# A change to a kernel

A Trainium2 kernel in raw Bass. Each change is traced through the code before it is run; then its result is given, and at the end why.

## The kernel

This version passes the check below. Parts that the changes do not touch are left out, as marked.

~~~python
from contextlib import ExitStack
import concourse.bass as bass
from concourse import mybir
ALU = mybir.AluOpType
ACT = mybir.ActivationFunctionType
F32 = mybir.dt.float32
I32 = mybir.dt.int32
U32 = mybir.dt.uint32
F16 = mybir.dt.float16
BF16 = mybir.dt.bfloat16
AX = mybir.AxisListType.X
P = 128
# ... lines 13 to 60 left out
def gnn(nc, x, src, dst, edge_attr, W1f, b1f, W2f, b2f, W1b, b1b, W2b, b2b, W1n, b1n, W2n, b2n, out):
    N, D = x.shape
    E = src.shape[0]
    DE = edge_attr.shape[1]
    H = W1f.shape[1]
    CE = P * U
    NCH = -(-E // CE)
    NCH += NCH % 2
    TILES = NCH * U
    PADS = NCH * CE - E
    TAILT, TAILP = divmod(E - (NCH - 1) * CE, P)
    assert 0 < E - (NCH - 1) * CE and TAILP
    WB = 4
    WIN = WB * P
    GB = 16
    SLACK = 12
    BIG = float(1 << 20)
# ... lines 78 to 83 stand in the diff
    SPARE_ROWS = 16
    RING = HALF + SPARE_ROWS
    BITS = 16
    V = 6
    PACK = 512 // V
    PACK_BANKS = -(-CTILES // PACK)
    SCRATCH = 32
    NT = -(-(N + P + PADS) // (P * 8)) * P * 8
    NQ = P * Q
    NN = N // NQ
    TAILN = (N - NN * NQ) // Q
    assert NN % 4 == 0 and TAILN * Q + NN * NQ == N and 0 < TAILN < P
    F = 2 * D + DE
    W0 = D + 1
    ZW = 528
    assert 2 * W0 * (NT // P) % ZW == 0 and ZW >= NT // P // NCH * 2 * D
    def dram(name, shape, dt):
# ... lines 101 to 103 left out
    means = [dram("means1", [NT, D], F32), dram("means2", [NT, D], F32), dram("y_rows", [NT, D], F32)]
# ... lines 105 to 119 left out
    with ExitStack() as ctx:
        scope = [ctx]
        def sb(name, shape, dt=F32):
            return ctx.enter_context(nc.sbuf_tensor(name, shape, dt))
        def sem(name):
            return scope[-1].enter_context(nc.semaphore(name))
        bank = [ctx.enter_context(nc.psum_tensor(f"bank{i}", [P, 512], F32)) for i in range(8)]
        ident = sb("ident", [P, P])
        before = sb("before", [P, U, P])
        trash = sb("trash", [P, 1])
        half = sb("half", [P, U])
        pad_row = sb("pad_row", [1, PADS], I32)
        zeros = sb("zeros", [P, ZW])
        col = [sb("src_col", [P, NCH, U], I32), sb("dst_col", [P, NCH, U], I32)]
        get = [sb("src_get", [P, NCH, U], I32), sb("dst_get", [P, NCH, U], I32)]
        get_row = sb("src_get_row", [P, NCH, U], I32)
        put_row = sb("src_put_row", [P, NCH, U], I32)
        trash_row = sb("trash_row", [P, 1])
        put_dst = sb("put_dst", [P, NCH, U], I32)
        rden = sb("rden", [P, NCH, U])
        eps = sb("eps", [P, 1])
        ones = sb("ones", [1, P])
        w1e = sb("w1e", [P, 2 * H])
        get_c = sb("get_c", [P, CTILES], I32)
        w2e = sb("w2e", [2 * H, 2 * D])
        w1n = sb("w1n", [4 * D, 2 * H])
        w2n = sb("w2n", [2 * H, 2 * D])
        b1e = sb("b1e", [2 * H, 1])
        b1nn = sb("b1nn", [2 * H, 1])
        b2e = sb("b2e", [1, 2 * D])
        b2nn = sb("b2nn", [P, Q, D])
        node_sums = sb("node_sums", [P, NBLK + SPAN, D])
        base_row = sb("base_row", [P, TILES], I32)
        hot_at = sb("hot_at", [P, NCH, U])
        steps = sb("steps", [P, WIN], F16)
        flag = sb("flag", [1, 1], I32)
        inactive = sb("inactive", [P, TILES])
        eps0 = sb("eps0", [P, 1])
        SRC, DST = 0, 1
        STORES = 4
        GATHERS = 8
        LATE = 8
        HALO = 16
        WH = CE + 2 * HALO
        assert BPT == 2 and WB * D == P and GB == 16
        def by_block(t, g, rows):
            return t[0:rows // P * P, :].rearrange("(b p) d -> p b d", p=P)[:, bass.ds(g * GB, GB), :]
        def by_run(t, g):
            return t[bass.ds(g * (GB * P), GB * P), :].rearrange("(p b) d -> p (b d)", p=P)
        def last_group(t, buf, store):
            full, rest = divmod(N - (NG - 1) * GB * P, P)
            at = (NG - 1) * GB * P
            whole = t[at:at + full * P, :].rearrange("(b p) d -> p b d", p=P)
            pairs = [(buf[:, 0:full, :], whole), (buf[0:rest, full:full + 1, :], t[at + full * P:N, :].unsqueeze(1))]
            return [(d, s) for s, d in pairs] if store else pairs
        def window_bases(c, eng):
            return nc.values_load_multi_w_load_instructions(
                base_row[0:1, bass.ds(c * U, U)], engines=[eng.engine], min_val=0, max_val=NBLK,
                skip_runtime_bounds_check_because="a base is an id below NT, over 128")[1]
        def front():
            with ExitStack() as lctx:
                def tmp(name, shape, dt=F32):
                    return lctx.enter_context(nc.sbuf_tensor(name, shape, dt))
                def pair(name, shape, dt=F32):
                    return [tmp(f"{name}{h}", shape, dt) for h in range(2)]
                scratch = node_sums[:, SCRATCH:, :].rearrange("p b d -> p (b d)")
                taken = [0]
                def carve(shape, dt=F32, size=4):
# ... lines 188 to 191 left out
                    assert taken[0] <= (NBLK + SPAN - SCRATCH) * D
# ... lines 193 to 224 left out
                lane_p, slot_no2 = carve([P, 1]), carve([P, TILES])
                lower, ones16, zeros16 = carve([P, P], BF16, 2), carve([P, P], BF16, 2), carve([P, P], BF16, 2)
                win_c, has_c, deg_c, share_c = (carve([P, CTILES]) for _ in range(4))
                neg_lane_no2 = carve([P, 1])
                taken[0] = 0
                chosen = [carve([P, U, WORDS]) for _ in range(2)]
                vals = carve([P, TILES, V], BF16, 2)
                pick = [carve([P, U, CW * P], BF16, 2) for _ in range(2)]
                packed = carve([P, CTILES, V])
                pick_far = [carve([P, CW * P]) for _ in range(2)]
                assert taken[0] <= nat_words
                FIRST = 5
                first_ids = tmp("first_ids", [P, FIRST * U], I32)
                into = tmp("into", [P, TILES, WB])
                into_c = tmp("into_c", [P, CTILES, WC])
                lane_at, lane_c_at = tmp("lane_at", [P, TILES]), tmp("lane_c_at", [P, CTILES])
                lane_no, one = tmp("lane_no", [P, P]), tmp("one", [P, 1])
                eps16 = tmp("eps16", [P, 1])
                off = tmp("off", [P, U, P])
                lanes, spread = pair("lanes", [P, U, P]), pair("spread", [P, U * WB * D])
                late = [tmp(f"late{q}", [P, CW, D]) for q in range(LATE)]
                x_in, x1_in, y_out = pair("x_in", [P, GB, D]), pair("x1_in", [P, GB, D]), pair("y_out", [P, GB, D])
                z, sq = tmp("z", [P, GB, D]), tmp("sq", [P, GB, D])
                src_rows += [t[:, :, :].rearrange("p b d -> p (b d)").bitcast(F16).rearrange("p (c e) -> p c e", c=2)
                             for t in x_in]
                ring = [tmp(f"ring{q}", [P, U, D]) for q in range(HALF)]
                ring += [t[:, U * q:U * q + U, :] for t in (*y_out, z, sq) for q in range(GB // U)]
                assert len(ring) == RING
                avg, var, rs, inv = (tmp(n, [P, GB]) for n in ("avg", "var", "rs", "inv"))
                def fsem(name):
                    handle = nc.alloc_semaphore(name="front_" + name)
                    front_sems.append(handle)
                    return handle
                (consts_ready, loaded, drawn, ids_in, pads_in, pad_written, emptied, halo_in, turned, ids_out, base_in,
                 ich, counted, nat_ready, runs_ready, bad_ready, place_ready, get_ready) = (fsem(n) for n in (
                     "consts_ready", "loaded", "drawn", "ids_in", "pads_in", "pad_written", "emptied", "halo_in",
                     "turned", "ids_out", "base_in", "ids_chain", "counted", "nat_ready", "runs_ready", "bad_ready",
                     "place_ready", "get_ready"))
                (dst_hot_ready, dst_hot_too, marked, table_ready, off_ready, src_hot_ready, src_hot_too, looked, chosen_ready, act_ready, ranked,
                 pick_ready, packed_ready, list_ready, lanes_off) = (
                     fsem(n) for n in (
# ... lines 266 to 283 left out
                def last_group_of(c):
                    return min((2 * U * c + SLACK + SPAN - 1) // GB, NG)
                def stores_of(q):
                    return len(range(q, NG, STORES))
                def group_of(g):
                    return node_sums[:, g * GB:min((g + 1) * GB, NBLK + SPAN), :]
                def tiles_of(k):
                    return CW if k else U
                def landed(n):
# ... lines 293 to 295 left out
                    return gathered[q], 16 * (sum(tiles_of(j) * whole for j in range(k)) + tiles_of(k) * (c // GATHERS + 1))
                def added_by(k, chunks):
                    return chunks + (k - 1) * NCH + U * NCH if k else U * chunks
                def early(c):
                    return ring[c // 2][:, CW * (c % 2):CW * (c % 2) + CW, :]
# ... lines 301 to 308 left out
                with nc.Block() as block:
                    @block.gpsimd
                    def _(pool):
# ... lines 312 to 326 left out
                        numbers(steps[:, :], [[1, WIN]])
# ... lines 328 to 338 left out
                        for n in range(NCH):
# ... lines 340 to 346 left out
                            for u in range(U):
                                pool.indirect_dma_start(
                                    ring[n % RING][:, u, :], None, x,
                                    bass.IndirectOffsetOnAxis((get[SRC][:, n, u:u + 1] if n >= FIRST else
                                                               first_ids[:, n * U + u:n * U + u + 1]).bitcast(U32), 0)
                                ).then_inc(gathered[n % GATHERS], 16)
                        pool.wait_ge(list_ready, 1)
                        pool.wait_ge(spread_ready, NCH)
                        for n in range(NCH, 3 * NCH):
                            k, c = divmod(n, NCH)
                            if c == 0:
                                for j in range(STORES):
                                    pool.wait_ge(stored[j], 16 * k * stores_of(j))
                            if c >= GATHERS:
                                pool.wait_ge(*landed(n - GATHERS))
                            if k == 2 and c >= LATE:
                                pool.wait_ge(spread_ready, n - LATE + 1)
# ... lines 364 to 371 stand in the diff
                        v = nc.vector
                        count = [0]
                        def step(ins):
                            count[0] += 1
                            ins.then_inc(ich, 1)
                            dve.wait_ge(ich, count[0])
                        v.memset(near[:, 0:HALO], -1).then_inc(emptied, 1)
                        v.memset(near[:, CE + HALO:], -1).then_inc(emptied, 1)
                        v.memset(zeros[:, :], 0.0)
                        for t in (w1e, w2e, w1n, w2n):
                            v.memset(t[:, :], 0.0).then_inc(emptied, 1)
# ... lines 383 to 388 stand in the diff
                        v.memset(zeros16, 0.0)
                        step(v.memset(ones_col, 1.0))
                        dve.wait_ge(ids_in, 16 * 4)
                        dve.wait_ge(pads_in, 32)
                        for k in (SRC, DST):
                            v.tensor_scalar(nat_f[k], nat[k], 0.0, None, ALU.add).then_inc(nat_ready, 1)
                        firsts = nat[DST].rearrange("q (a j) -> q a j", a=U)[:, :, 0:1]
                        assert P == 1 << 7
                        step(v.tensor_scalar(base_nat.unsqueeze(2), firsts, 7, None, ALU.arith_shift_right))
                        dve.wait_ge(consts_ready, 3)
                        step(v.scalar_tensor_tensor(out=base_near, in0=due, scalar=float(-SLACK), in1=base_nat,
                                                    op0=ALU.add, op1=ALU.max))
                        v.scalar_tensor_tensor(out=base_ok, in0=due, scalar=float(SLACK), in1=base_near,
                                               op0=ALU.add, op1=ALU.min).then_inc(nat_ready, 1)
                        for k in (SRC, DST):
                            dve.wait_ge(turned, k + 1)
                            for a in range(U):
# ... lines 406 to 443 left out
                        def rows_of(out, ids):
                            assert P == 128 and GB == 16
                            at = tuple(slice(0, m) for m in out.shape)
                            lo7, lo11, part = (t[at] for t in (blocks, groups, row_part))
                            step(v.tensor_scalar(lo7, ids, 7, None, ALU.arith_shift_right))
                            step(v.tensor_scalar(lo11, ids, 11, None, ALU.arith_shift_right))
                            step(v.tensor_scalar(part, ids, float(GB), None, ALU.mult))
                            step(v.scalar_tensor_tensor(out=part, in0=lo7, scalar=float(1 - GB * P), in1=part,
                                                        op0=ALU.mult, op1=ALU.add))
                            step(v.scalar_tensor_tensor(out=out, in0=lo11, scalar=float(GB * P - GB), in1=part,
# ... lines 454 to 471 left out
                        v.tensor_scalar(place, hot_at[:, :, :], -1.0, float(WIN), ALU.max, ALU.min).then_inc(place_ready, 1)
# ... lines 473 to 567 left out
                        for c in range(NCH):
                            h = c % 2
                            hold(dve, packed_ready, c - 1)
                            for u in range(U - (h == 0)):
                                w = P if u == 0 else CW * P
# ... lines 573 to 584 left out
                        step(v.scalar_tensor_tensor(out=has_c, in0=packed[:, :, 2], scalar=float(P), in1=packed[:, :, 1],
                                                    op0=ALU.mult, op1=ALU.add))
                        step(v.scalar_tensor_tensor(out=get_c[:, :], in0=has_c, scalar=float(P), in1=packed[:, :, 0],
                                                    op0=ALU.mult, op1=ALU.add))
                        step(v.tensor_scalar(deg_c, packed[:, :, 5], 1.0, None, ALU.max))
                        v.tensor_scalar(has_c, packed[:, :, 5], 0.0, None, ALU.is_gt)
                        step(v.reciprocal(share_c, deg_c))
                        step(v.tensor_tensor(out=share_c, in0=share_c, in1=has_c, op=ALU.mult))
                        rel_c, near_c = (t.rearrange("p (c j) -> p c j", j=CW) for t in (packed[:, :, 4], win_c))
                        for j in range(CW):
                            ins = v.tensor_scalar(near_c[:, :, j], rel_c[:, :, j], float(-NEXT * j), None, ALU.add)
                        step(ins)
                        for m in range(WC):
                            ins = v.scalar_tensor_tensor(out=into_c[:, :, m], in0=win_c, scalar=float(m), in1=share_c,
                                                         op0=ALU.is_equal, op1=ALU.mult)
                        step(v.tensor_tensor(out=win_c, in0=win_c, in1=has_c, op=ALU.mult))
                        v.tensor_reduce(top[:, 0:1], hot, AX, ALU.max)
# ... lines 602 to 608 stand in the diff
                        dve.wait_ge(counted, 1)
                        v.tensor_scalar(flag[:, :], bank[3][0:1, 0:1], 0.0, None, ALU.is_equal).then_inc(list_ready, 1)
                        def products(n):
                            k, c = divmod(n, NCH)
                            h = n % 2
                            dve.wait_ge(*landed(n))
                            rows = (ring[c % RING][:, :, :], early(c), late[c % LATE][:, :, :])[k]
                            t, w, weights = (CW, WC, into_c) if k else (U, WB, into)
                            hold(dve, summed, n - 1)
                            if k == 0:
                                v.tensor_scalar(lanes[h][:, U - 1, :], steps[:, 0:P], -2.0,
                                                lane_at[:, c * U + U - 1:c * U + U], ALU.mult, ALU.is_equal)
                            v.tensor_tensor(out=spread[h][:, :].rearrange("p (t w d) -> p t w d", t=t, w=w),
                                            in0=rows.unsqueeze(2).broadcast_to([P, t, w, D]),
                                            in1=weights[:, c * t:(c + 1) * t, :].unsqueeze(3).broadcast_to([P, t, w, D]),
                                            op=ALU.mult).then_inc(spread_ready, 1)
                        def adds(n):
                            k, c = divmod(n, NCH)
                            t, w = (1, SPAN) if k else (U, WB)
                            if k == 0:
                                dve.wait_ge(emptied_sums, last_group_of(c) + 1)
                            bases = nc.values_load_multi_w_load_instructions(
                                base_row[0:1, c * U:c * U + t], engines=[nc.vector.engine], min_val=0, max_val=NBLK,
                                skip_runtime_bounds_check_because="a base is bounded in its row")[1]
                            dve.wait_ge(summed, n + 1)
                            for u in range(t):
                                hold(dve, added, added_by(k, c) + u)
                                o = node_sums[:, bass.ds(bases[u], w), :]
# ... lines 637 to 693 left out
                    def _(pe):
# ... lines 695 to 744 left out
                        for c in range(NCH):
# ... lines 746 to 748 left out
                            for j in range(CW):
                                b, t = divmod(c * CW + j, PACK)
                                for u in range(j, U):
                                    ins = nc.tensor.matmul(bank[4 + b][:, t * V:(t + 1) * V],
                                                           pick[c % 2][:, u, j * P:(j + 1) * P], vals[:, c * U + u, :],
                                                           start=(u == j), stop=(u == U - 1))
                            ins.then_inc(packed_ready, 1)
                        pe.wait_ge(bad_ready, 1)
                        nc.tensor.matmul(bank[3][0:1, 0:1], bad, ones_col, start=True, stop=False)
                        nc.tensor.matmul(bank[3][0:1, 0:1], order_any, ones_col[0:NCH, :], start=False, stop=True
                                         ).then_inc(counted, 1)
                        for n in range(3 * NCH):
                            h, k = n % 2, n // NCH
                            t, w = (CW, WC * D) if k else (U, WB * D)
                            pe.wait_ge(lanes_ready, n + 1)
                            pe.wait_ge(spread_ready, n + 1)
                            hold(pe, added, added_by(*divmod(n - 1, NCH)) if n > 1 else 0)
# ... lines 766 to 775 stand in the diff
                                                           spread[h][:, u * w:(u + 1) * w], start=True, stop=True)
                            ins.then_inc(summed, 1)
                    @block.sync
                    def _(sp):
                        whole = (NCH - 1) * CE
                        for k, ids in ((SRC, src), (DST, dst)):
                            sp.dma_start(nat[k][0:NCH - 1, :], ids[0:whole].rearrange("(c e) -> c e", e=CE)
                                         ).then_inc(ids_in, 16)
                            sp.dma_start(nat[k][NCH - 1:NCH, 0:E - whole], ids[whole:E].unsqueeze(0)).then_inc(ids_in, 16)
                        sp.wait_ge(drawn, 1)
                        for k in (SRC, DST):
                            sp.dma_start(nat[k][NCH - 1:NCH, E - whole:], pad_row[:, :]).then_inc(pads_in, 16)
                        sp.wait_ge(ids_in, 64)
                        sp.wait_ge(pads_in, 32)
                        for k in (DST, SRC):
                            sp.dma_start(pad_ids[k].rearrange("(c e) -> c e", c=NCH), nat[k]).then_inc(pad_written, 16)
                        sp.wait_ge(nat_ready, 3)
                        sp.dma_start(base_dram.rearrange("(q a) -> q a", a=U), base_ok).then_inc(ids_out, 16)
# ... lines 794 to 826 left out
                        def load_x(g):
                            hold(sp, blended, g - 1)
                            sp.dma_start(x1_in[g % 2][:, :, :].rearrange("p b d -> p (b d)"), by_run(means[0], g)
# ... lines 830 to 835 left out
                        for k in range(2):
                            for g in range(NG):
# ... lines 838 to 847 left out
                                sp.dma_start(by_run(means[k], g), group_of(g).rearrange("p b d -> p (b d)")
                                             ).then_inc(stored[g % STORES], 16)
                                sp.dma_start(backward[k][bass.ds(g * (GB * P), GB * P), :].rearrange(
                                    "(p r) d -> p (r d)", p=P), zeros[:, 0:GB * D]).then_inc(zeroed, 16)
                        load_x(NG - 1)
                        for g in range(NG):
                            h = g % 2
                            sp.wait_ge(y_ready, g + 1)
                            sp.dma_start(by_run(means[2], g), y_out[h][:, :, :].rearrange("p b d -> p (b d)")
# ... lines 857 to 866 left out
                    def _(act):
# ... lines 868 to 911 left out
                        for c in range(0, NCH, 2):
                            i = c // 2
                            hold(act, pick_too, i - 1)
                            nc.scalar.activation(pick_far[i % 2], steps[:, 0:CW * P], ACT.Square,
# ... lines 916 to 924 left out
                        def lane_hots(n):
                            k, c = divmod(n, NCH)
                            h = n % 2
                            w, t, at = (CW, CW, lane_c_at) if k else (U, U - 1, lane_at)
# ... lines 929 to 935 left out
                            nc.scalar.activation(lanes[h][:, 0:t, :], off[:, 0:t, :], ACT.Relu, bias=one[:, 0:1],
# ... lines 937 to 963 left out
                        nc.scalar.copy(group_of(NG), zeros[:, 0:SPAN * D].rearrange("p (b d) -> p b d", d=D)
# ... lines 965 to 981 left out
        def get_col(k, c):
            return col[k][:, bass.ds(c, 1), :].rearrange("p a u -> p (a u)").unsqueeze(2)
        def layer(k):
# ... lines 985 to 992 left out
            with ExitStack() as lctx:
# ... lines 994 to 1012 left out
                with nc.Block() as block:
                    @block.sync
                    def _(sp):
# ... lines 1016 to 1018 left out
                        def body(c, h, j):
                            hold(sp, same_ready, c - 1)
                            sp.dma_start(rows[h][:, :], row_of[DST][bass.ds(c, 1), :].broadcast_to([P, CE])
                                         ).then_inc(rows_in[h], 16)
                            sp.dma_start(nxt[bass.ds(c * (per * P), per * P), :].rearrange("(p r) d -> p (r d)", p=P),
# ... lines 1024 to 1029 left out
                    def _(dve):
# ... lines 1031 to 1034 left out
                        def stage_get(c, h):
                            nc.vector.tensor_scalar(ix_get[h][:, :], get[SRC][:, bass.ds(c, 1), :].squeeze(1), 0.0,
                                                    None, ALU.add).then_inc(get_ready, 1)
                        def body(c, h, j):
# ... lines 1039 to 1048 left out
                            if k == 0:
# ... lines 1050 to 1053 left out
                                ids = col[DST][:, bass.ds(c, 1), :].squeeze(1)
# ... lines 1055 to 1060 left out
                                chain.step(nc.vector.tensor_scalar(put_dst[:, bass.ds(c, 1), :].squeeze(1), t1[:, :],
                                                                   2.0, None, ALU.mult))
                            else:
# ... lines 1064 to 1067 left out
                                r = rden[:, bass.ds(c, 1), :].squeeze(1)
# ... lines 1069 to 1084 left out
                            nc.vector.tensor_tensor(out=ix_put[h][:, :], in0=put_dst[:, bass.ds(c, 1), :].squeeze(1),
# ... lines 1086 to 1088 left out
                    def _(pool):
                        if k == 0:
                            pool.wait_ge(ones_set, 2)
                        def body(s, h, j, gather=True, scatter=True):
# ... lines 1093 to 1098 left out
                            for u in range(U):
                                if gather:
                                    pool.indirect_dma_start(
                                        got[h][:, u, 0:w_in], None, source,
                                        bass.IndirectOffsetOnAxis(ix_get[h][:, u:u + 1].bitcast(U32), 0)
                                    ).then_inc(gathered[h], 16)
                                if scatter:
                                    pool_hold(pool, scattered[u % 2], 16 * ((U // 2) * (s - 2) + u // 2))
                                    pool.indirect_dma_start(
                                        halves, bass.IndirectOffsetOnAxis(ix_put[h][:, u:u + 1].bitcast(U32), 0),
# ... lines 1109 to 1145 left out
        def node_views(t, width):
            main = t[0:NN * NQ, :].rearrange("(c p q) d -> c p (q d)", p=P, q=Q)
            tail = t[NN * NQ:N, :].rearrange("(p q) d -> p (q d)", q=Q)
            def view(c, parts):
                return tail if parts < P else main[bass.ds(c, 1), :, :].squeeze(0)
# ... lines 1151 to 1238 left out
        def edges_general():
            with ExitStack() as lctx:
# ... lines 1241 to 1258 left out
                with nc.Block() as block:
                    @block.sync
                    def _(sp):
                        def body(c, h, j):
                            hold(sp, same_ready, c - 1)
                            for k in (SRC, DST):
                                sp.dma_start(rows[k][h][:, :], row_of[k][bass.ds(c, 1), :].broadcast_to([P, CE])
# ... lines 1266 to 1271 left out
                            else:
                                sp.dma_start(feat[h][:, :, 2 * D:], attr_main[bass.ds(c, 1), :, :, :].squeeze(0)
# ... lines 1274 to 1276 left out
                    def _(pool):
                        def body(s, h, j, gather=True, scatter=True):
# ... lines 1279 to 1284 left out
                            for u in range(U):
                                for k, at in ((DST, 0), (SRC, D)):
                                    if gather:
                                        pool.indirect_dma_start(
                                            feat[h][:, u, at:at + D], None, y_table,
                                            bass.IndirectOffsetOnAxis(ix_get[k][h][:, u:u + 1].bitcast(U32), 0)
                                        ).then_inc(gathered[h], 16)
                                for k, at in ((DST, 0), (SRC, D)):
                                    if scatter:
                                        pool_hold(pool, scattered[k], 16 * (U * (s - 2) + u))
                                        pool.indirect_dma_start(
                                            flow_rows, bass.IndirectOffsetOnAxis(ix_put[k][h][:, u:u + 1].bitcast(U32), 0),
# ... lines 1297 to 1309 left out
                    def _(dve):
                        chain = Chain(dve, ech, 6)
                        v = nc.vector
                        def stage_get(c, h):
                            for k in (SRC, DST):
                                ins = v.tensor_scalar(ix_get[k][h][:, :], get[k][:, bass.ds(c, 1), :].squeeze(1), 0.0,
                                                      None, ALU.add)
                            ins.then_inc(get_ready, 1)
                        def body(c, h, j):
# ... lines 1319 to 1330 left out
                            ids = col[SRC][:, bass.ds(c, 1), :].squeeze(1)
# ... lines 1332 to 1342 left out
                            v.tensor_scalar(ix_put[DST][h][:, :], put_dst[:, bass.ds(c, 1), :].squeeze(1), 0.0, None,
# ... lines 1344 to 1394 left out
        def set_window(hot, c, u):
            return nc.vector.tensor_scalar(hot[:, u, :], steps[:, :], hot_at[:, bass.ds(c, 1), u:u + 1].squeeze(1),
                                           None, ALU.is_equal)
        def sum_windows(hot, parts, banks, w):
            for u in range(U):
                for m in range(WB):
                    at = ((u % 2) * WB + m) * W0
                    for i, part in enumerate(parts):
                        ins = nc.tensor.matmul(banks[u // 2][:, at:at + w], hot[:, u, m * P:(m + 1) * P],
                                               part[:, u, 0:w], start=(i == 0), stop=(i == len(parts) - 1))
            return ins
        def add_window(added, banks, base, u, w):
            t = node_sums[:, bass.ds(base, WB), 0:w]
            at = (u % 2) * WB * W0
            nc.vector.tensor_tensor(
                out=t, in0=t, in1=banks[u // 2][:, at:at + WB * W0].rearrange("p (m w) -> p m w", w=W0)[:, :, 0:w],
                op=ALU.add).then_inc(added, 1)
        def edges_fast():
            with ExitStack() as lctx:
                def buf(name, shape, dt=F32):
                    return lctx.enter_context(nc.sbuf_tensor(f"h_{name}", shape, dt))
                def pair(name, shape, dt=F32):
                    return [buf(f"{name}{h}", shape, dt) for h in range(2)]
                DS = D + 1
                rows, same = pair("rows", [P, CE], I32), pair("same", [P, U, 2 * P], BF16)
                at, y_win, pick = pair("at", [P, CE], F16), pair("y_win", [P, U, WB, D]), pair("pick", [P, WB, CE], BF16)
                y_hi, y_mid, y_lo = (buf(n, [P, U, WB, D], BF16) for n in ("y_hi", "y_mid", "y_lo"))
                y_rest = buf("y_rest", [P, U, WB, D])
                feat, feat_t, hid = pair("feat", [P, U, F]), pair("feat_t", [P, CE]), pair("hid", [2 * H, CE])
                sums = pair("sums", [P, U, DS])
                hi, mid_, lo = (pair(n, [P, U, 2 * D + 1], BF16) for n in ("hi", "mid", "lo"))
                rest, hot = pair("rest", [P, U, 2 * D]), pair("hot", [P, U, WIN], BF16)
                ix_put = pair("put_src", [P, U], I32)
                AHEAD = 4
                y_src = [buf(f"y_src{q}", [P, CW, D]) for q in range(AHEAD)]
                slot_at, unpack = pair("slot_at", [P, CE], F16), pair("unpack", [P, CW, CE], BF16)
                s_rest, s_parts = buf("s_rest", [P, CW, D]), [buf(f"s_part{i}", [P, CW, D], BF16) for i in range(3)]
                slot_of = buf("slot_of", [P, CW])
                r0, z0, sq0 = pair("r0", [P, U, D]), buf("z0", [P, U, D]), buf("sq0", [P, U, D])
                avg0, var0, rs0, inv0 = (buf(n, [P, U]) for n in ("avg0", "var0", "rs0", "inv0"))
                away, later, put = (buf(n, [P, U]) for n in ("away", "later", "put"))
                node_of = buf("node_of", [P, WB])
                rank, weight, twice = buf("rank", [P, 1]), buf("weight", [P, 1]), buf("twice", [P, 1])
                ones16 = buf("ones16", [1, P], BF16)
                earlier = buf("earlier", [P, 1], BF16)
                b2_rest = [buf(f"b2_rest{i}", [1, 2 * D]) for i in range(2)]
                b2_part = [buf(f"b2_part{i}", [1, U, 2 * D], BF16) for i in range(3)]
                rows_in, attrs_in, scattered, at_in, y_in = (
                    [sem(f"h_{n}{h}") for h in range(2)]
                    for n in ("rows_in", "attrs_in", "scattered", "at_in", "y_in"))
                gathered = [sem(f"h_gathered{q}") for q in range(AHEAD)]
                r0_in, slot_in = [sem(f"h_r0_in{h}") for h in range(2)], [sem(f"h_slot_in{h}") for h in range(2)]
                z0_ready, sq0_ready, var0_ready, rs0_ready, y0_ready, zch = (sem(f"h_{n}") for n in (
                    "z0_ready", "sq0_ready", "var0_ready", "rs0_ready", "y0_ready", "source_chain"))
                unpack_ready, s_hi_ready, s_rest_ready, s_mid_ready, s_lo_ready = (sem(f"h_{n}") for n in (
# ... lines 1450 to 1466 left out
                with nc.Block() as block:
                    @block.sync
                    def _(sp):
                        def body(c, h, j, q, r):
                            hold(sp, z0_ready, c - 1, alone=True)
                            sp.dma_start(r0[h][:, :, :], rows0[:, bass.ds(c, 1), :].rearrange(
                                "p a (u d) -> p (a u) d", d=D)).then_inc(r0_in[h], 16)
                            hold(sp, pick_ready, c - 1, alone=True)
                            sp.dma_start(at[h][:, :], place_dram[bass.ds(c, 1), :].broadcast_to([P, CE])
# ... lines 1476 to 1478 left out
                            for u in range(U):
                                sp.dma_start(y_win[h][:, u, :, :], y_lanes[:, bass.ds(bases[u], WB), :]
                                             ).then_inc(y_in[h], 16)
                            hold(sp, unpack_ready, c - 1, alone=True)
                            sp.dma_start(slot_at[h][:, :], slot_dram[bass.ds(c, 1), :].broadcast_to([P, CE])
                                         ).then_inc(slot_in[h], 16)
                            hold(sp, turned, c - 1, alone=True)
                            if known(c, lambda c: c == NCH - 1):
                                sp.dma_start(feat[h][:, 0:TAILT, 2 * D:], attr_tail).then_inc(attrs_in[h], 16)
                                sp.dma_start(feat[h][0:TAILP, TAILT:TAILT + 1, 2 * D:], edge_attr[E - TAILP:E, :]
                                             .unsqueeze(1)).then_inc(attrs_in[h], 16)
                            else:
                                sp.dma_start(feat[h][:, :, 2 * D:], attr_main[bass.ds(c, 1), :, :, :].squeeze(0)
                                             ).then_inc(attrs_in[h], 16)
                            hold(sp, same_ready, c - 1, alone=True)
                            sp.dma_start(rows[h][:, :], row_of[SRC][bass.ds(c, 1), :].broadcast_to([P, CE])
                                         ).then_inc(rows_in[h], 16)
                        edges_over(sp, body)
                    @block.gpsimd
                    def _(pool):
                        for n in range(NCH + AHEAD):
                            m = n - AHEAD
                            if n < NCH:
# ... lines 1502 to 1509 stand in the diff
                                pool.wait_ge(sums_ready, m + 1)
                                for u in range(U):
                                    if u % 2 == 0:
                                        hold(pool, scattered[u // 2], 16 * (U // 2) * m)
                                    pool.indirect_dma_start(
                                        backward[u // 2], bass.IndirectOffsetOnAxis(
                                            ix_put[m % 2][:, u:u + 1].bitcast(U32), 0),
                                        sums[m % 2][:, u, 0:D], None, compute_op=ALU.add).then_inc(scattered[u // 2], 16)
                        for half_sem in scattered:
                            pool.wait_ge(half_sem, 16 * U // 2 * NCH)
                    @block.vector
                    def _(dve):
                        chain = Chain(dve, ech, 3)
                        v = nc.vector
                        setup = Chain(dve, set_up, 12)
                        setup.step(v.tensor_scalar(rank[:, :], trash[:, :], float(-N), None, ALU.add))
                        setup.step(v.tensor_scalar(rank[:, :], rank[:, :], -1.1, 70.0, ALU.mult, ALU.add))
                        for j in range(CW):
# ... lines 1528 to 1535 left out
                        for i, t in enumerate((b2e, b2_rest[0])):
# ... lines 1537 to 1547 left out
                        def unpack_hots(c, h, j):
                            hold(dve, slot_in[h], 16 * (j + 1))
                            hold(dve, turned, c - 1)
                            for a in range(CW):
                                ins = v.tensor_scalar(unpack[h][:, a, :], slot_at[h][:, :], slot_of[:, a:a + 1], None,
                                                      ALU.is_equal)
                            ins.then_inc(unpack_ready, 1)
                        def src_rest(c, q):
                            hold(dve, s_hi_ready, c + 1)
                            v.tensor_tensor(out=s_rest[:, :, :], in0=y_src[q][:, :, :], in1=s_parts[0][:, :, :],
# ... lines 1558 to 1574 left out
                        def finish0(c, h):
                            hold(dve, rs0_ready, c + 1)
                            zchain.step(v.reciprocal(inv0[:, :], rs0[:, :]))
                            zchain.step(v.tensor_tensor(out=inv0[:, :], in0=inv0[:, :], in1=inactive[:, bass.ds(c * U, U)],
# ... lines 1579 to 1631 left out
                        def targets(c, h):
                            chain.body(c)
                            ids = put_row[:, bass.ds(c, 1), :].squeeze(1)
# ... lines 1635 to 1652 left out
                        def body(c, h, j, q, r):
# ... lines 1654 to 1665 left out
                            if ahead:
                                spread0(c + 1)
                                src_rest(c + 1, (q + 1) % AHEAD)
# ... lines 1669 to 1686 left out
                    def _(pe):
                        def y_at_dst(c, h, j):
# ... lines 1689 to 1692 left out
                            for u in range(U):
                                for m in range(WB):
                                    for i, part in enumerate(parts):
                                        ins = nc.tensor.matmul(
                                            y_bank[:, u * D:(u + 1) * D], pick[h][:, m, u * P:(u + 1) * P],
                                            part[:, u, m, :], start=(m == i == 0),
                                            stop=(m == WB - 1 and i == len(parts) - 1))
                            ins.then_inc(picked, 1)
                        def flow_products(c, h):
                            hold(pe, rest_ready, c)
                            for i, part in enumerate(b2_part):
                                nc.tensor.matmul(flow_bank[:, 0:U * 2 * D], ones16[:, :],
                                                 part[:, :, :].rearrange("p u w -> p (u w)"), start=(i == 0), stop=False)
# ... lines 1706 to 1710 left out
                        def flow_sums(c, h):
# ... lines 1712 to 1716 left out
                            for u in range(U):
                                o = sums_bank[:, u * DS:(u + 1) * DS]
                                own, other = same[h][:, u, u % 2 * P:(u % 2 + 1) * P], same[h][:, u ^ 1, u % 2 * P:(u % 2 + 1) * P]
                                for i, part in enumerate(parts):
                                    nc.tensor.matmul(o, own, part[:, u, D:], start=(i == 0), stop=False)
                                if u % 2:
                                    ins = nc.tensor.matmul(o[:, D:], other, earlier[:, :], start=False, stop=True)
                                else:
                                    for i, part in enumerate(parts):
                                        nc.tensor.matmul(o[:, 0:D], other, part[:, u + 1, D:2 * D], start=False, stop=(i == 2))
                            ins.then_inc(summed, 1)
                            hold(pe, hot_ready, c + 1)
                            hold(pe, added, U * c)
                            sum_windows(hot[h], (hi[h], mid_[h], lo[h]), win_banks, D).then_inc(windowed, 1)
                        def body(c, h, j, q, r):
                            hold(pe, y0_ready, c + 1)
                            hold(pe, attrs_in[h], 16 * (j + 1) + 16 * known(c, lambda c: c == NCH - 1))
                            hold(pe, placed, c + 1)
                            hold(pe, turned_out, c - 1)
                            for u in range(U):
                                nc.tensor.transpose(bank[h][0:F, u * P:(u + 1) * P], feat[h][:, u, :], ident[:, :])
                            hold(pe, unpack_ready, c + 1)
# ... lines 1739 to 1745 stand in the diff
                                y_at_dst(c + 1, 1 - h, j + h)
                            hold(pe, turned_out, c + 1)
                            hold(pe, hid_ready, c)
                            nc.tensor.matmul(hid_bank[:, :], w1e[:, :], feat_t[h][:, :], start=True, stop=True
                                             ).then_inc(hid_mm, 1)
                            if not known(c, lambda c: c < 1):
                                flow_sums(c - 1, 1 - h)
                            flow_products(c, h)
                        pe.wait_ge(set_up, 12)
                        pe.wait_ge(weight_ready, 3)
                        y_at_dst(0, 0, 0)
                        edges_over(pe, body)
                        flow_sums(NCH - 1, 1)
                    @block.scalar
                    def _(act):
                        def split(c, h):
                            hold(act, flow_mm, c + 1)
# ... lines 1763 to 1781 left out
                        def src_hi(c, q, r):
                            hold(act, gathered[q], 16 * CW * (r + 1))
                            hold(act, turned, c)
                            nc.scalar.copy(s_parts[0][:, :, :], y_src[q][:, :, :]).then_inc(s_hi_ready, 1)
# ... lines 1786 to 1800 left out
                        def body(c, h, j, q, r):
# ... lines 1802 to 1809 left out
                            if ahead:
                                square0(c + 1)
                                src_hi(c + 1, (q + 1) % AHEAD, r + (q + 1) // AHEAD)
# ... lines 1813 to 1842 left out
        def nodes_out(fast):
            n = "s" if fast else "n"
            tail_parts = P if fast else TAILN
            with ExitStack() as lctx:
# ... lines 1847 to 1871 left out
                with nc.Block() as block:
# ... lines 1873 to 1891 left out
                    def _(pool):
                        def body(c, h, j, parts):
                            if fast:
                                pool_hold(pool, turned, 2 * (c - 1))
                                nc.gpsimd.tensor_copy(fb[h][:, :, 0:D], node_sums[:, bass.ds(c * GB, GB), 0:D]
# ... lines 1897 to 1948 left out
                    def _(act):
# ... lines 1950 to 1961 left out
                        def load_y(c, h):
                            hold(act, z_ready, c - 1)
                            act.dma_start(yb[h][:, :, :], y_lanes[:, bass.ds(c * GB, GB), :]).then_inc(y_in[h], 16)
# ... lines 1965 to 2006 left out
                    def _(dve):
# ... lines 2008 to 2035 left out
                        def spread(c, h, parts):
# ... lines 2037 to 2039 left out
                        def body(c, h, j, parts):
# ... lines 2041 to 2043 left out
                            if not (isinstance(c, int) and c == 0):
                                spread(c - 1, 1 - h, P)
                        over_chunks(dve, body)
                        norm(NN - 1, 1, NN // 2 - 1, P)
                        spread(NN, 0, tail_parts)
# ... lines 2049 to 2082 left out
~~~

## The check

Each version is built for the chip and then run in the instruction-level simulator with its race detector on. The run must end, and the outputs must be finite and agree with the reference within bounds. A version can fail by a data race, a semaphore race, a deadlock, NaN or inf, wrong values, a read of memory that it has not written, or a refusal by the build. The simulator fills memory that was never written with NaN and refuses most reads of bytes that still belong to an earlier tile.

## Change 1, to the kernel above

~~~diff
--- before.py
+++ after.py
@@ -78,6 +78,7 @@
     CW = 2
     WC = 8
     NEXT = 3
+    FILLED = (P, P - 16)
     SPAN = NEXT * (CW - 1) + WC
     CTILES = NCH * CW
     HALF = NCH // 2
@@ -364,8 +365,8 @@
                             row = early(c) if k == 1 else late[c % LATE][:, :, :]
                             for j in range(CW):
                                 pool.indirect_dma_start(
-                                    row[:, j, :], None, means[k - 1],
-                                    bass.IndirectOffsetOnAxis(get_c[:, CW * c + j:CW * c + j + 1].bitcast(U32), 0)
+                                    row[0:FILLED[j], j, :], None, means[k - 1],
+                                    bass.IndirectOffsetOnAxis(get_c[0:FILLED[j], CW * c + j:CW * c + j + 1].bitcast(U32), 0)
                                 ).then_inc(gathered[c % GATHERS], 16)
                     @block.vector
                     def _(dve):
@@ -383,6 +384,8 @@
                         v.memset(ones[:, :], 1.0)
                         v.memset(eps[:, :], EPS)
                         v.memset(eps16[:, :], 16 * EPS)
+                        for t in late:
+                            v.memset(t[:, :, :], 0.0)
                         v.memset(eps0[:, :], EPS / 1.5625)
                         v.memset(one[:, :], 1.0)
                         v.memset(ones16, 1.0)
@@ -602,7 +605,7 @@
                         v.tensor_reduce(top[:, 2:3], win_c, AX, ALU.max)
                         step(v.tensor_reduce(top[:, 3:4], win_c, AX, ALU.min))
                         v.tensor_scalar(bads[:, 3:4], top[:, 3:4], 0.0, None, ALU.is_lt)
-                        for i, over_it in enumerate((WIN, CW * P + 1, WC)):
+                        for i, over_it in enumerate((WIN, sum(FILLED) + 1, WC)):
                             ins = v.tensor_scalar(bads[:, i:i + 1], top[:, i:i + 1], float(over_it), None, ALU.is_ge)
                         step(ins)
                         v.tensor_reduce(bad, bads, AX, ALU.add).then_inc(bad_ready, 1)
@@ -766,10 +769,11 @@
                             if k:
                                 both = (WC - NEXT) * D
                                 nc.tensor.matmul(bank[h][:, 0:w], lanes[h][:, 0, :], spread[h][:, 0:w], start=True, stop=False)
-                                nc.tensor.matmul(bank[h][:, NEXT * D:w], lanes[h][:, 1, :], spread[h][:, w:w + both],
+                                nc.tensor.matmul(bank[h][:, NEXT * D:w], lanes[h][0:FILLED[1], 1, :],
+                                                 spread[h][0:FILLED[1], w:w + both],
                                                  start=False, stop=True)
-                                ins = nc.tensor.matmul(bank[h][:, w:SPAN * D], lanes[h][:, 1, :],
-                                                       spread[h][:, w + both:2 * w], start=True, stop=True)
+                                ins = nc.tensor.matmul(bank[h][:, w:SPAN * D], lanes[h][0:FILLED[1], 1, :],
+                                                       spread[h][0:FILLED[1], w + both:2 * w], start=True, stop=True)
                             else:
                                 for u in range(t):
                                     ins = nc.tensor.matmul(bank[h][:, u * w:(u + 1) * w], lanes[h][:, u, :],
@@ -1502,8 +1506,9 @@
                                 hold(pool, s_rest_ready, n - AHEAD + 1)
                                 for j in range(CW):
                                     pool.indirect_dma_start(
-                                        y_src[n % AHEAD][:, j, :], None, means[2],
-                                        bass.IndirectOffsetOnAxis(get_c[:, CW * n + j:CW * n + j + 1].bitcast(U32), 0)
+                                        y_src[n % AHEAD][0:FILLED[j], j, :], None, means[2],
+                                        bass.IndirectOffsetOnAxis(
+                                            get_c[0:FILLED[j], CW * n + j:CW * n + j + 1].bitcast(U32), 0)
                                     ).then_inc(gathered[n % AHEAD], 16)
                             if m >= 0:
                                 pool.wait_ge(put_ready, m + 1)
@@ -1739,7 +1744,8 @@
                             hold(pe, s_lo_ready, c + 1)
                             for a in range(CW):
                                 for i, part in enumerate(s_parts):
-                                    ins = nc.tensor.matmul(bank[h][3 * D:, :], part[:, a, :], unpack[h][:, a, :],
+                                    ins = nc.tensor.matmul(bank[h][3 * D:, :], part[0:FILLED[a], a, :],
+                                                           unpack[h][0:FILLED[a], a, :],
                                                            start=(a == i == 0), stop=(a == CW - 1 and i == 2))
                             ins.then_inc(turned, 1)
                             if not known(c, lambda c: c == NCH - 1):
~~~

### Trace

1. Hunks in order.
 - Constants: `FILLED = (P, P - 16)`, i.e. (128, 112).
 - Front gather, k = 1, 2: destination rows and `get_c` offsets are cut to `0:FILLED[j]`. Touches `ring` (through `early`), `late`, `gathered[c % GATHERS]`.
 - DVE start: adds a memset of each of the 8 `late` tensors.
 - Overflow test: limit for `top[:, 1]` goes from 257 to 241.
 - PE, k > 0: the two lane-1 matmuls contract over 112 partitions of `lanes` and `spread`, into `bank[h]`.
 - Fast-edge gather: `y_src[..][0:FILLED[j], j, :]`, `gathered[n % AHEAD]`.
 - Fast-edge PE: `s_parts` and `unpack` are cut to `0:FILLED[a]`, into `bank[h][3 * D:, :]`.

2. Sizes. `WB * D == P` with WB = 4 gives D = 32. A 512-column fp32 bank holding `u * P` slices fits U = 4, so CE = 512. SPAN = 3·1 + 8 = 11. For j = 0 every slice is still 0:128; only j = 1 changes.

3. Front gather counts. Each trip issues CW = 2 indirect DMAs, each adding 16. `landed` expects `16 * (... + tiles_of(k) * (c // GATHERS + 1))` with `tiles_of` = 2 for k > 0. The number of DMAs is unchanged, and a gpsimd DMA is software-generated: per the Trainium skill's DMA page all 16 engines post their increment whatever the shape. 112 partitions therefore still yield 16, and no wait changes value.

4. Operand legality. Offsets `[0:112, 1]` and data `[0:112, 32]` agree in row count. `.bitcast(U32)` of an I32 slice keeps its size. Both start at partition 0. Nothing here breaks a stated rule.

5. Does `products` read rows 112..127 of slot 1 that no one wrote? It reads `rows` in full: `early(c)` for k = 1 and `late[c % LATE][:, :, :]` for k = 2.
 - k = 1: `early(c)` is `ring[c // 2][:, 2 * (c % 2):...]`. c = 0 uses ring[0] tiles 0..1, c = 1 uses ring[0] tiles 2..3, and c = NCH-1 uses ring[HALF-1]. At k = 0 the pool wrote `ring[n % RING][:, u, :]` for n = 0..NCH-1, all 128 partitions and all u. Every index below HALF is hit, so the leftovers are finite x rows.
 - k = 2: `late` gets no k = 0 write. The new memset covers all 8 tensors in full, and c = 8 reuses late[0], whose upper rows remain 0.0. That gap is closed by `v.memset(t[:, :, :], 0.0)`.

6. Is the memset ordered before the pool's DMA write into `late`? The pool first waits `list_ready` 1 and `spread_ready` NCH, then the k = 2 waits. `list_ready` is incremented by a DVE instruction far behind the memset, after many `step` trips that wait on `ich`, e.g. `step(v.memset(ones_col, 1.0))`. VectorE is strict FIFO, and the write comes after DVE's k = 0 products. The DVE's own read in `products` is equally far behind. No other printed code uses `late` earlier. The order holds.

7. Reuse of `late`: c = 8 at k = 2 waits `spread_ready, n - LATE + 1`, meaning the product of c = 0 is done. The smaller write stays inside the region that wait guards.

8. Front PE. For k > 0, w = WC·D = 256. The first matmul writes columns 0:256 with start=True and K = 128. The second writes 96:256, width both = 5·32 = 160, with start=False. The third writes 256:352, width 96, reading spread 256+160 = 416 to 512. The 112-partition slices of `lanes` and `spread` match each other, and output columns and M are as before. Start flags are as before too, so the has_written behaviour is unchanged.

9. Are real rows dropped? Slot s sits in tile s // 128, lane s % 128. Lanes 112..127 of tile 1 are slots 240..255. The bound `sum(FILLED) + 1` = 241 with is_ge marks a count of 241 as bad, while 240 occupied slots are 0..239 and end exactly at lane 111. If `top[:, 1]` is that count, which the old bound 257 = 256 + 1 supports, the limit is exact. A bad count feeds `bads`, `bad`, bank[3] and `flag`, which chooses between `edges_general` and the fast path. The line computing `top[:, 1]` is left out. With an exact bound, omitted lanes have share weight 0 through `has_c`, and the sums agree.

10. Fast-edge gather. Two DMAs per n, 32 in total. `src_hi` waits `16 * CW * (r + 1)` = 32 on the first round of q. This matches.

11. Are rows 112..127 of `y_src[q][:, 1, :]` ever written? The ACT line `nc.scalar.copy(s_parts[0][:, :, :], y_src[q][:, :, :])` and the DVE subtraction in `src_rest` both read all 128 partitions. No printed line sets `y_src` otherwise, and the diff adds no memset. This is a real exposure; what matters is what those bytes hold.

12. Placement. `y_src` is a raw SBUF tensor, reusing space that `front` released. Bytes allocated ahead of it in `edges_fast`: rows 4096, same 4096, at 2048, y_win 4096, pick 8192, y_hi/mid/lo 3072, y_rest 2048, feat about 2.5K, feat_t 4096, hid 4096, sums 1056, hi/mid/lo 3120, rest 2048, hot 8192. That is about 53 KB, and `y_src` takes 1 KB more.
 `front` from the same base has off 2048, lanes 4096, spread 4096, late 2048, x_in/x1_in/y_out 12288 and z/sq 4096, about 29 KB with the small ones. Add roughly 152 B per chunk for into, into_c, lane_at and lane_c_at, and HALF rings of 512 B, i.e. 256 B per chunk.
 `BPT == 2` makes node blocks about 8 per chunk. The elaborate reuse of `node_sums` as scratch and of `y_out` as ring space suggests a large NCH. At NCH near 98 `front` reaches about 69 KB, and 53 KB falls inside the rings, which are fully written with finite rows. At NCH near 40 it would end near 46 KB. N and E are not printed, so this leans to covered without being proved.

13. If those bytes are finite leftovers, does anything use them? s_parts rows 112..127 at a = 1 hold leftovers, but the matmul now reads `part[0:FILLED[a], a, :]` and `unpack[h][0:FILLED[a], a, :]`. That cut closes the path to the output. The intervening copy and subtraction are per-partition, so nothing leaks to other lanes.

14. Does the leftover read race with `front`'s writes? `front` runs in an earlier Block, and the rings' last accesses are consumed there. Later DMA rounds into `y_src` touch only 0:112 of slot 1, so they add no overlap on the upper rows.

15. Fast PE flags: start=(a == i == 0) is on a full 128-row contraction, and the last has a = 1, i = 2. The output is partitions 96..127, and both operands have 112 partitions starting at 0. This is legal, and `turned` still gets one increment.

16. Weighing. Semaphore counts, order, shapes and capacity all close. The riskiest new access is the full-height read of `y_src` slot 1 rows 112..127. Its values are kept from the result by `part[0:FILLED[a], a, :]`, and its bytes probably hold finite data from `front`'s rings. If they were never written, the failure would be an unwritten read at the first `src_hi`. The forecast is a pass, with that as the main doubt.

Verdict before the run: it passes the check (chance of passing: 66 in 100).

### Result

The version read memory that it had not written, or went out of bounds.

~~~text
RuntimeError: Attempt to read data for sbuf tensor h_y_src0 (id: 155) accessed memory that's potentially conflicting with
  - ring17 (line 183, 
~~~

## Trying a fix

Step 11 found it. `h_y_src0` is `y_src[0]`; `ring17`, at line 183, is a `front` buffer whose bytes slot 1's ungathered rows 112 to 127 likely still hold. Finite leftovers do not help: the full-height read is refused. The message is cut after that line number.

~~~diff
--- before.py
+++ after.py
@@ -1507,7 +1507,8 @@
                                 for j in range(CW):
                                     pool.indirect_dma_start(
-                                        y_src[n % AHEAD][0:FILLED[j], j, :], None, means[2],
+                                        y_src[n % AHEAD][0:P if n < AHEAD else FILLED[j], j, :], None, means[2],
                                         bass.IndirectOffsetOnAxis(
-                                            get_c[0:FILLED[j], CW * n + j:CW * n + j + 1].bitcast(U32), 0)
+                                            get_c[0:P if n < AHEAD else FILLED[j],
+                                                  CW * n + j:CW * n + j + 1].bitcast(U32), 0)
                                     ).then_inc(gathered[n % AHEAD], 16)
                             if m >= 0:
~~~

The first AHEAD = 4 trips fill all 128 rows of both slots in every `y_src` buffer, as before the change, and `src_hi` already waits for 32 per round. Later trips gather 112 rows of slot 1 and leave finite rows above. No semaphore, count or space is added, and a memset's race with the first gathers is avoided. What remains is a hidden second fault, perhaps at a left-out reader; a pass is likely. Chance of passing: 86 in 100.

The patched version passed the check.

The pass bears out the cause: with `0:P if n < AHEAD else FILLED[j]` the full-height readers meet bytes of their own buffer. It is a cure and adds no wait, but the first four trips give up the cut to 112 rows. The run does not single out the reading instruction, and the patched version was not run on a chip. Narrowing the printed readers, the copy in `src_hi` and the subtraction in `src_rest`, was not tried.

## Why change 1 failed

The deciding rule comes from the check's text: most reads of bytes that still belong to an earlier tensor are refused, and the full-height read here was, whatever value they hold and whether or not a later product drops them. Before the change the 128-partition gather wrote every byte of a buffer before `src_hi` and `src_rest` read it at full height.

On a chip, likely only the checker objects (not run). By the code the ring holds gathered rows of `x` and `means[0]`, the copy and subtraction stay within a partition, and `part[0:FILLED[a], a, :]` keeps those rows out of the product.

The trace in hindsight. The forecast of a pass was wrong. Step 11 had the full-height read and the missing fill, but its last clause, that what matters is what those bytes hold, is false under this check. Step 12 then went wrong in counting bytes covered by `front`'s rings as safe. Step 13 is right that the leftover values do not reach the product, but that does not make the read allowed. The check treats an earlier tensor's bytes as no better than unwritten ones, so both branches of step 12 fail, whatever NCH is.

The byte sums in step 12 recount correctly: about 53 KB before `y_src`, about 29 KB of fixed `front` buffers. With NCH near 98, `ring17` would start close to the same 53 KB, as far as the printed allocations show. Step 16 repeats the error by naming only never-written bytes as a failure. The semaphore counts in steps 3 and 10 hold.

To carry over. When a write into a scoped SBUF buffer is narrowed, list every reader of that buffer and check that each is narrowed too or that the remaining bytes are filled under the same tensor before it reads them. For most reads, finite leftovers of a released tensor do not satisfy this checker, even if the rows are dropped later.
